# Deeper look-ahead for the second layer's one-hot matrices: built, transposed and copied further ahead of the group that uses them

A Trainium2 kernel in raw Bass, reviewed for correctness before it was run.

## The reference

~~~python
import numpy as np
import jax
import jax.numpy as jnp
def _softmax(x, axis=-1):
    return jax.nn.softmax(x, axis=axis)
def _gelu(x):
    return jax.nn.gelu(x, approximate=True)
def _silu(x):
    return jax.nn.silu(x)
def _sigmoid(x):
    return jax.nn.sigmoid(x)
def _layernorm(x, axis=-1, eps=1e-05):
    m = jnp.mean(x, axis=axis, keepdims=True)
    v = jnp.var(x, axis=axis, keepdims=True)
    return (x - m) / jnp.sqrt(v + eps)
def _scatter_add(tgt, idx, src, axis=0):
    return tgt.at[idx].add(src)
def _segment_sum(src, seg, n):
    return jax.ops.segment_sum(src, seg, n)
kernel_name = 'mk_gnn_resnorm_d2_gnn_r8_7e9587'
def setup_inputs(seed: int=0):
    np.random.seed(seed)
    _w = jnp.asarray
    def _rec_inputs():
        import jax
        import jax.numpy as jnp
        _gk = jax.random.key(seed)
        x = -0.0001006 + 1 * jax.random.normal(jax.random.fold_in(_gk, 1), (12500, 96), jnp.float32)
        _s = jax.random.randint(jax.random.fold_in(_gk, 2), (100000,), 0, 12500, jnp.int32)
        _d = jax.random.randint(jax.random.fold_in(_gk, 3), (100000,), 0, 12500, jnp.int32)
        _loop = jnp.arange(12500, dtype=jnp.int32)
        src = jnp.concatenate([_s, _d, _loop])
        dst = jnp.concatenate([_d, _s, _loop])
        _o = jnp.argsort(dst, stable=True)
        src = src[_o]
        dst = dst[_o]
        edge_attr_96 = 5.93493e-05 + 1.00006 * jax.random.normal(jax.random.fold_in(_gk, 12), (212500, 96), jnp.float32)
        return (x, src, dst, edge_attr_96)
    x, src, dst, edge_attr_96 = _rec_inputs()
    def _L0_gnn_setup():
        import jax, jax.numpy as jnp
        import numpy as np
        EPS = 1e-07
        BETA = 1.0
        key = jax.random.key(seed)
        k1, k2, k3, k4 = jax.random.split(key, 4)
        N, E, D_IN, D_OUT = (6250, 100000, 96, 96)
        feat = jax.random.normal(k1, (N, D_IN), dtype=jnp.float32)
        src = jax.random.randint(k2, (E,), 0, N, dtype=jnp.int32)
        dst = jax.random.randint(k3, (E,), 0, N, dtype=jnp.int32)
        W = jax.random.normal(k4, (D_IN, D_OUT), dtype=jnp.float32) / np.sqrt(D_IN)
        b = jnp.zeros((D_OUT,), dtype=jnp.float32)
        return {'feat': feat, 'src': src, 'dst': dst, 'W': W, 'b': b}
    _L0_gnn_all = _L0_gnn_setup()
    _L0_gnn_in = {k: v for k, v in _L0_gnn_all.items() if k in ('W', 'b')}
    del _L0_gnn_all
    def _L1_gnn_setup():
        import jax, jax.numpy as jnp
        import numpy as np
        N_NODES = 6250
        N_EDGES = 100000
        IN_DIM = 96
        NUM_HEADS = 8
        HEAD_DIM = IN_DIM // NUM_HEADS
        key = jax.random.key(seed)
        ks = jax.random.split(key, 11)
        s = 1.0 / np.sqrt(IN_DIM)
        return {'x': jax.random.normal(ks[0], (N_NODES, IN_DIM), dtype=jnp.float32), 'edge_index': jax.random.randint(ks[1], (2, N_EDGES), 0, N_NODES, dtype=jnp.int64), 'edge_attr': jax.random.normal(ks[2], (N_EDGES, IN_DIM), dtype=jnp.float32), 'Wq': jax.random.normal(ks[3], (IN_DIM, IN_DIM), dtype=jnp.float32) * s, 'bq': jax.random.normal(ks[4], (IN_DIM,), dtype=jnp.float32) * s, 'Wk': jax.random.normal(ks[5], (IN_DIM, IN_DIM), dtype=jnp.float32) * s, 'bk': jax.random.normal(ks[6], (IN_DIM,), dtype=jnp.float32) * s, 'We': jax.random.normal(ks[7], (IN_DIM, IN_DIM), dtype=jnp.float32) * s, 'be': jax.random.normal(ks[8], (IN_DIM,), dtype=jnp.float32) * s, 'Wv': jax.random.normal(ks[9], (IN_DIM, IN_DIM), dtype=jnp.float32) * s, 'bv': jax.random.normal(ks[10], (IN_DIM,), dtype=jnp.float32) * s}
    _L1_gnn_all = _L1_gnn_setup()
    _L1_gnn_in = {k: v for k, v in _L1_gnn_all.items() if k in ('Wq', 'bq', 'Wk', 'bk', 'We', 'be', 'Wv', 'bv')}
    del _L1_gnn_all
    return {'x': x, 'src': src, 'dst': dst, 'edge_attr_96': edge_attr_96, 'L0_gnn_W': _L0_gnn_in['W'], 'L0_gnn_b': _L0_gnn_in['b'], 'L1_gnn_Wq': _L1_gnn_in['Wq'], 'L1_gnn_bq': _L1_gnn_in['bq'], 'L1_gnn_Wk': _L1_gnn_in['Wk'], 'L1_gnn_bk': _L1_gnn_in['bk'], 'L1_gnn_We': _L1_gnn_in['We'], 'L1_gnn_be': _L1_gnn_in['be'], 'L1_gnn_Wv': _L1_gnn_in['Wv'], 'L1_gnn_bv': _L1_gnn_in['bv']}
def reference(x, src, dst, edge_attr_96, L0_gnn_W, L0_gnn_b, L1_gnn_Wq, L1_gnn_bq, L1_gnn_Wk, L1_gnn_bk, L1_gnn_We, L1_gnn_be, L1_gnn_Wv, L1_gnn_bv):
    import jax
    import jax.numpy as jnp
    def _L0_gnn_ref(feat, src, dst, W, b):
        import jax, jax.numpy as jnp
        import numpy as np
        EPS = 1e-07
        BETA = 1.0
        N = feat.shape[0]
        m = jax.nn.relu(feat[src]) + EPS
        logits = BETA * m
        seg_max = jax.ops.segment_max(logits, dst, num_segments=N)
        ex = jnp.exp(logits - seg_max[dst])
        denom = jax.ops.segment_sum(ex, dst, num_segments=N)
        a = ex / denom[dst]
        msg = jax.ops.segment_sum(a * m, dst, num_segments=N)
        feats = feat + msg
        return feats @ W + b
    def _L1_gnn_ref(x, edge_index, edge_attr, Wq, bq, Wk, bk, We, be, Wv, bv):
        import jax, jax.numpy as jnp
        import numpy as np
        N_NODES = 6250
        N_EDGES = 100000
        IN_DIM = 96
        NUM_HEADS = 8
        HEAD_DIM = IN_DIM // NUM_HEADS
        N = x.shape[0]
        H, D = (NUM_HEADS, HEAD_DIM)
        Q_h = (x @ Wq + bq).reshape(N, H, D)
        K_h = (x @ Wk + bk).reshape(N, H, D)
        V_h = (x @ Wv + bv).reshape(N, H, D)
        E = (edge_attr @ We + be).reshape(-1, H, D)
        src_idx = edge_index[0]
        dst_idx = edge_index[1]
        src = K_h[src_idx]
        dest = Q_h[dst_idx]
        score = src * dest / jnp.sqrt(jnp.asarray(D, x.dtype))
        score = score * E
        score = jnp.exp(jnp.clip(score.sum(-1, keepdims=True), -5.0, 5.0))
        msg = V_h[src_idx] * score
        wV = jax.ops.segment_sum(msg, dst_idx, num_segments=N)
        Z = jax.ops.segment_sum(score, dst_idx, num_segments=N)
        h_out = wV / (Z + 1e-06)
        return h_out.reshape(N, H * D)
    edge_index = jnp.stack([src, dst])
    x = _layernorm(x + _L0_gnn_ref(x, src, dst, L0_gnn_W, L0_gnn_b), axis=-1)
    x = _layernorm(x + _L1_gnn_ref(x, edge_index, edge_attr_96, L1_gnn_Wq, L1_gnn_bq, L1_gnn_Wk, L1_gnn_bk, L1_gnn_We, L1_gnn_be, L1_gnn_Wv, L1_gnn_bv), axis=-1)
    return x
_drawn_inputs = setup_inputs
def setup_inputs(seed=0):
    import zlib
    import numpy as np
    out = dict(_drawn_inputs(seed))
    spreads = {'L0_gnn_b': (0.0, 0.1)}
    factors = {}
    for name, (base, spread) in spreads.items():
        noise = np.random.default_rng([zlib.crc32(name.encode()), seed]).standard_normal(out[name].shape)
        drawn = base * np.exp(spread * noise) if base else spread * noise
        out[name] = jnp.asarray(drawn.astype(out[name].dtype))
    for name, factor in factors.items():
        out[name] = (out[name] * factor).astype(out[name].dtype)
    return out
~~~

## The kernel before

This version passed the check below.

Parts that the change does not touch are left out, as marked.

~~~python
from contextlib import ExitStack
import concourse.bass as bass
from concourse import mybir
from concourse.alu_op_type import AluOpType as ALU
FP32 = mybir.dt.float32
I32 = mybir.dt.int32
ACT = mybir.ActivationFunctionType
AX = mybir.AxisListType
DVE_ENGINE = mybir.EngineType.DVE
PE_ENGINE = mybir.EngineType.PE
POOL_ENGINE = mybir.EngineType.Pool
ACT_ENGINE = mybir.EngineType.Activation
SP_ENGINE = mybir.EngineType.SP
P = 128
NODES, EDGES, D, HEADS = 12500, 212500, 96, 8
HD = D // HEADS
NT = -(-NODES // P)
ET = -(-EDGES // P)
G = 4
NG = -(-ET // G)
TAIL_ROWS = -(-(EDGES - (ET - 1) * P) // 32) * 32
WIN = 64
CT = 4
CN = CT * P
FULL = -(-NT // CT) - 1
NC = FULL + min(2, NT - FULL * CT)
PER = -(-(CN * EDGES) // (NODES * G * P))
LAG = 4
RINGC = 4
RN = RINGC * CN
SW = RN + WIN
SLOTS = RINGC * CT
W0 = 2 * D
R0 = 8
R1 = 6
RO = 4
RE = 4
QA = 3
PACE = 3
XP = 7
XN = NT // XP
HV = HD + 1
W1 = HEADS * HV
KV = D + W1
TINY = 1e-37
LIMIT = 64.0
EPS_MSG, EPS_LN, EPS_Z, CLIP = 1e-7, 1e-5, 1e-6, 5.0
def tiles_of_group(g):
    return min(G, ET - g * G)
def first_tile(c):
    return c * CT if c <= FULL else NT - 1
def tiles_of_chunk(c):
    return min(CT, (NT if c == NC - 1 else NT - 1) - c * CT) if c <= FULL else 1
def last_group(c):
    if c < FULL:
        return min(PER * (c + 1) + (LAG if c < FULL - 1 else 0), NG - 1)
    return NG - 1 if c == NC - 1 else (NT - 1) * EDGES // (NODES * G)
WIDE = {"turn": 1, "copy": 2, "out": 3, "stats": 4, "root": 4, "norm": 6, "turn_x1": 7, "copy_x1": 7, "project": 8,
        "evict": 8, "turn1": 2, "quot1": 2, "stats1": 3, "norm1": 5, "root1": 5}
NEAR = {"turn": 0, "copy": 0, "out": 1, "stats": 2, "root": 1, "norm": 3, "turn_x1": 3, "copy_x1": 2, "project": 3,
# ... lines 61 to 65 left out
def build(nc, x, src_pt, dst_pt, first, ids, edge_t, w0, wqkv, we, out):
    ctx = ExitStack()
    with ctx:
        def sb(name, shape, dt=FP32):
            return ctx.enter_context(nc.sbuf_tensor(name, shape, dt))
        def ps(name, shape, dt=FP32):
            return ctx.enter_context(nc.psum_tensor(name, shape, dt))
        def sem(name):
            return ctx.enter_context(nc.semaphore(name))
        query = nc.dram_tensor("query", (NT * P + P, D), FP32, kind="Internal").ap()
        key_value = nc.dram_tensor("key_value", (NT * P, KV), FP32, kind="Internal").ap()
        state0 = nc.dram_tensor("state0", (NT * P, 3 * D), FP32, kind="Internal").ap()
        state1 = nc.dram_tensor("state1", (NT * P, W1), FP32, kind="Internal").ap()
        projection = nc.dram_tensor("projection", (P, D), FP32, kind="Internal").ap()
        x1 = sb("x1", [P, NT, D])
        sums0 = sb("sums0", [P, SLOTS * W0])
        sums1 = sb("sums1", [W1, SW])
        rows = sb("rows", [P, R1, G, KV])
        src_i = sb("src_i", [P, NG * G], I32)
        rel = sb("rel", [P, NG, G])
        lane = sb("lane", [P, NG, G])
        base = sb("base", [P, NG], I32)
        slot = sb("slot", [1, NG], I32)
        halves = sb("halves", [1, NG, 2], I32)
        done_to = sb("done_to", [P, (NG // PER + 2) * PER], I32)
        ahead = sb("ahead", [P, NG])
        ex = sb("ex", [P, 2, G, 2 * D])
        onehot = sb("onehot", [P, RO, G, P])
        onehot_t = sb("onehot_t", [P, 2, 2, P])
        ea = sb("ea", [D + 1, RE, G, P])
        qw = sb("qw", [P, RE, 2 * D])
        prod = sb("prod", [P, 2, G, D])
        score = sb("score", [P, 2, G, HEADS])
        vals = sb("vals", [P, 2, G, W1])
        merged = sb("merged", [P, CT, D])
        mt = sb("mt", [D + 1, CN])
        x1t = sb("x1t", [D + 1, CN])
        qkv = sb("qkv", [P, 2, CT, D + KV])
        ys = sb("ys", [P, CT, D])
        outs = sb("outs", [P, 2, CT, D])
        bn = sb("bn", [P, CT, 6])
        mv = sb("mv", [P, CT, 2])
        inv = sb("inv", [P, CT])
        warm = sb("warm", [1, 1])
        std = sb("std", [P, CT])
        zr = sb("zr", [P, CT, HEADS])
        iota_i = sb("iota_i", [P, P], I32)
        iota_w = sb("iota_w", [P, P])
        ident = sb("ident", [P, P])
        zeros = sb("zeros", [P, 3 * D])
        ones = sb("ones", [1, P])
        w0_sb = sb("w0_sb", [D + 1, D])
        wqkv_sb = sb("wqkv_sb", [D + 1, D + KV])
        we_sb = sb("we_sb", [D + 1, D])
        xmax = sb("xmax", [P, XP])
        both = sb("both", [P, 2])
        lim = sb("lim", [P, 4])
        top1 = sb("top1", [1, 4])
        gneg = sb("gneg", [P, 1])
        flag = sb("flag", [1, 1], I32)
        xr = rows[:, :, :, :].rearrange("p a b c -> p (a b c)")[:, 0:R0 * G * D].rearrange(
            "p (a b c) -> p a b c", b=G, c=D)
        dst_i = qkv[:, :, :, :].rearrange("p a b c -> p (a b c)")[:, 0:NG * G].bitcast(I32)
        line = qkv[0:1, :, :, :].rearrange("p a b c -> p (a b c)")
        e_ids = line[:, 0:2 * P].bitcast(I32)
        e_state, e_row, e_diff, e_query, e_proj, e_prod = (
            line[:, lo:hi] for lo, hi in ((3 * D, 6 * D), (6 * D, 6 * D + KV), (9 * D, 11 * D), (11 * D, 12 * D),
                                          (12 * D, 13 * D), (13 * D, 14 * D)))
        onehot1 = onehot[:, :, :, :].rearrange("p a b c -> p (a b c)")[:, 0:RO * G * WIN].rearrange(
            "p (a b c) -> p a b c", b=G, c=WIN)
        banks = ps("banks", [P, 8, 512])
        ps_sum0 = [banks[:, b, 0:W0] for b in range(2)]
        ps_lane = [banks[:, b, W0:W0 + P] for b in range(2)]
        ps_mt = banks[0:D, 2, :]
        ps_relu = [banks[:, 6 + b, 0:G * D].rearrange("p (a b) -> p a b", b=D) for b in range(2)]
        ps_y = banks[:, 2, 0:CT * D].rearrange("p (a b) -> p a b", b=D)
        ps_merged = banks[:, 3, 0:CT * D].rearrange("p (a b) -> p a b", b=D)
        ps_xt = banks[0:D, 3, :]
        ps_qkv = [banks[:, 4 + b, 0:D + KV] for b in range(2)]
        ps_misc = banks[:, 7, :]
        ps_e = [banks[:, b, 0:G * D] for b in range(2)]
        ps_q = [banks[:, 2 + b, 0:G * D] for b in range(2)]
        ps_t = banks[:, 4, 0:2 * P]
        ps_sum1 = [banks[0:W1, 5 + b, 0:WIN] for b in range(2)]
        ps_iota = [banks[:, 5 + b, WIN:2 * WIN] for b in range(2)]
        ps_exp = [banks[:, 5 + b, 2 * WIN:2 * WIN + G * HEADS].rearrange("p (a b) -> p a b", b=HEADS)
                  for b in range(2)]
        ps_z = banks[:, 7, 0:CT * W1].rearrange("p (a b) -> p a b", b=W1)
        s_src = [sem(f"s_src{b}") for b in range(2)]
        s_dst = sem("s_dst")
        s_x = [sem(f"s_x{b}") for b in range(XP)]
        s_w = sem("s_w")
# ... lines 158 to 201 left out
        s_oh1 = sem("s_oh1")
        s_tr1 = sem("s_tr1")
        s_oht = sem("s_oht")
        s_ee = sem("s_ee")
        s_qe = sem("s_qe")
        s_pk = sem("s_pk")
        s_pe = sem("s_pe")
# ... lines 209 to 265 left out
        def _(sp):
# ... lines 267 to 283 left out
            sp.dma_start(dst_i[:, :], dst_pt).then_inc(s_dst, 16)
            sp.dma_start(base[:, :], first.to_broadcast([P, NG])).then_inc(s_dst, 16)
            sp.dma_start(src_i[:, R0 * G:NG * G], src_pt[:, R0 * G:NG * G]).then_inc(s_src[1], 16)
            for b in range(XP):
# ... lines 288 to 317 left out
            with sp.If(1 - irregular(sp, SP_ENGINE)):
                def load_edges(g):
                    r, n = g % RE, tiles_of_group(g)
                    if g >= RE:
                        sp.wait_ge(s_ee, g - RE + 1)
                    sp.dma_start(ea[0:D, r, 0:n, :], edge_t[g].rearrange("c (k e) -> c k e", e=P)[:, 0:n, :]
                                 ).then_inc(s_ea[r], 16)
                def load_queries(g, node):
                    r = g % RE
                    if g >= RE:
                        sp.wait_ge(s_qe, g - RE + 1)
                    for half in range(2):
                        sp.dma_start(qw[half * WIN:(half + 1) * WIN, r, half * D:(half + 1) * D],
                                     query[bass.ds(node, WIN), :]).then_inc(s_qw[r], 16)
                for g in range(RE):
                    load_edges(g)
# ... lines 334 to 352 left out
            with sp.If(irregular(sp, SP_ENGINE)):
                flat0 = state0.rearrange("(k p) c -> p k c", p=P)
                flat1 = state1.rearrange("(k p) c -> p k c", p=P)
                sp.dma_start(flat0, zeros[:, :].unsqueeze(1).to_broadcast([P, NT, 3 * D])).then_inc(s_prep, 16)
                sp.dma_start(flat1, zeros[:, 0:W1].unsqueeze(1).to_broadcast([P, NT, W1])).then_inc(s_prep, 16)
                sp.wait_ge(s_prep, 32)
                edge_by_edge([(e_row[:, 0:D], x, "src"), (e_state, state0, "dst")], s_eids, s_load, s_new,
# ... lines 360 to 391 left out
        def _(pool):
            pool.iota(iota_i[:, :], pattern=[[1, P]], base=0, channel_multiplier=0).then_inc(s_const, 1)
            pool.memset(ident[:, :], 1.0).then_inc(s_const, 1)
            pool.wait_ge(s_const, 2)
            pool.affine_select(out=ident[:, :], in_=ident[:, :], compare_op=ALU.is_equal, fill=0.0,
                               base=0, pattern=[[-1, P]], channel_multiplier=1).then_inc(s_const, 1)
            pool.iota(done_to[:, :], pattern=[[CN, NG // PER + 2], [0, PER]], base=-CN,
# ... lines 399 to 401 left out
                pool.indirect_dma_start(
                    out=to[0:n, r, u, :], out_offset=None, in_=table,
                    in_offset=bass.IndirectOffsetOnAxis(ap=src_i[0:n, g * G + u:g * G + u + 1], axis=0)
                ).then_inc(s, 16)
            def gather(g, r, to, table, s):
                for u in range(tiles_of_group(g)):
                    gather_tile(g, u, r, to, table, s)
            pool.wait_ge(s_src[0], 16)
            for g in range(R0):
                gather(g, g, xr, x, s_row[g])
            pool.wait_ge(s_src[1], 16)
            with pool.If(1 - irregular(pool, POOL_ENGINE)):
                for g in range(R0, NG):
                    pool.wait_ge(s_sum, min(g - PACE, 2 * (g - R0)) + 1)
                    gather(g, g % R0, xr, x, s_row[g % R0])
                for b in range(2):
                    pool.wait_ge(s_kvw[b], 16 * ((NC + 1 - b) // 2))
                for g in range(NG):
                    if g < PACE:
                        gather(g, g % R1, rows, key_value, s_row1[g % R1])
                    else:
                        pool.wait_ge(s_sum1, g - PACE + 1)
                        gather_tile(g, 0, g % R1, rows, key_value, s_row1[g % R1])
                        marks = ((s_tr1, g - PACE + 3), (s_ee, g - PACE + 3), (s_qe, g - PACE + 3))
                        for u in range(1, tiles_of_group(g)):
                            s_mark, n_done = marks[u - 1]
                            pool.wait_ge(s_mark, n_done)
                            gather_tile(g, u, g % R1, rows, key_value, s_row1[g % R1])
                pool.nop(nofuse=True)
        @block.tensor
        def _(pe):
            pe.wait_ge(s_const, 4)
            pe.wait_ge(s_both, 2)
            for j in range(2):
                last = nc.tensor.transpose(ps_misc[0:1, j * P:(j + 1) * P], both[:, j:j + 1], ident[:, :])
            last.then_inc(s_flat, 1)
            pe.wait_ge(s_top, 1)
            pe.wait_ge(s_init, 1)
            nc.tensor.matmul(ps_misc[:, 2 * P:2 * P + 1], ones[:, :], top1[:, 2:3], start=True,
                             stop=True).then_inc(s_spread, 1)
            def turn_merged(c):
                pe.wait_ge(s_msg, c + 1)
                if c:
                    pe.wait_ge(s_yx, c)
                for u in range(tiles_of_chunk(c)):
                    last = nc.tensor.transpose(ps_mt[:, u * P:(u + 1) * P], merged[:, u, :], ident[:, :])
                last.then_inc(s_mtr, 1)
            def nodes_out(c):
# ... lines 450 to 452 left out
                for u in range(tiles_of_chunk(c)):
                    last = nc.tensor.matmul(ps_y[:, u, :], mt[:, u * P:(u + 1) * P], w0_sb[:, :], start=True, stop=True)
                last.then_inc(s_y, 1)
            def turn_nodes(c):
# ... lines 457 to 459 left out
                for u in range(tiles_of_chunk(c)):
                    last = nc.tensor.transpose(ps_xt[:, u * P:(u + 1) * P], x1[:, first_tile(c) + u, :], ident[:, :])
                last.then_inc(s_xtr, 1)
            def project_nodes(c):
                pe.wait_ge(s_x1t, c + 1)
                for u in range(tiles_of_chunk(c)):
                    k = first_tile(c) + u
                    if k >= 2:
                        pe.wait_ge(s_ev, k - 1)
                    nc.tensor.matmul(ps_qkv[k % 2], x1t[:, u * P:(u + 1) * P], wqkv_sb[:, :],
                                     start=True, stop=True).then_inc(s_qkv, 1)
            def turn_sums(c, n_added):
# ... lines 472 to 476 left out
                for u in range(tiles_of_chunk(c)):
                    lo = ring(c) + u * P
                    last = nc.tensor.transpose(ps_z[:, u, :], sums1[:, lo:lo + P], ident[0:W1, 0:W1])
                last.then_inc(s_z, 1)
            with pe.If(1 - irregular(pe, PE_ENGINE)):
                def sum_rows(g):
                    b, r, n = g % 2, g % RO, tiles_of_group(g)
                    pe.wait_ge(s_p, g + 1)
                    for u in range(n):
                        last = nc.tensor.matmul(ps_sum0[b], onehot[:, r, u, :], ex[:, b, u, :],
                                                start=u == 0, stop=u == n - 1)
                    last.then_inc(s_sum, 1)
# ... lines 489 to 496 left out
                        if stage(c, "project") == at:
                            project_nodes(c)
                for g in range(NG):
                    sum_rows(g)
                    node_stages(g - 1)
                for at in range(NG - 1, NG + 9):
                    node_stages(at)
                pe.wait_ge(s_add, NG)
                pe.wait_ge(s_norm, NC)
                pe.wait_ge(s_x1t, NC)
                pe.wait_ge(s_ev, NT)
                def edge_products(g):
                    b, r = g % 2, g % RE
                    pe.wait_ge(s_ea[r], 16 * (g // RE + 1))
                    for u in range(tiles_of_group(g)):
                        last = nc.tensor.matmul(ps_e[b][:, u * D:(u + 1) * D], ea[:, r, u, :], we_sb[:, :],
                                                start=True, stop=True)
                    last.then_inc(s_ee, 1)
                def query_rows(g):
                    b, r = g % 2, g % RE
                    pe.wait_ge(s_oht, g + 1)
                    pe.wait_ge(s_qw[r], 32 * (g // RE + 1))
                    for j in range(2):
                        last = nc.tensor.matmul(ps_q[b][:, 2 * j * D:2 * (j + 1) * D], onehot_t[:, b, j, :],
                                                qw[:, r, :], start=True, stop=True)
                    last.then_inc(s_qe, 1)
                def turn_onehot(g):
                    if g < 2:
                        pe.wait_ge(s_oh1, g + 1)
                    if g == 1:
                        pe.wait_ge(s_oht, g)
                    for j in range(2):
                        last = nc.tensor.transpose(
                            ps_t[:, j * P:(j + 1) * P],
                            onehot1[:, g % RO, 2 * j:2 * j + 2, :].rearrange("p a b -> p (a b)"), ident[:, :])
                    last.then_inc(s_tr1, 1)
                def sum_values(g):
                    b, n = g % 2, tiles_of_group(g)
                    pe.wait_ge(s_vals, g + 1)
                    for u in range(n):
                        last = nc.tensor.matmul(ps_sum1[b], vals[:, b, u, :], onehot1[:, g % RO, u, :],
                                                start=u == 0, stop=u == n - 1)
                    last.then_inc(s_sum1, 1)
                turn_onehot(0)
                edge_products(0)
                query_rows(0)
                turn_onehot(1)
                for g in range(NG):
                    if g + 1 < NG:
                        edge_products(g + 1)
                        query_rows(g + 1)
                    sum_values(g)
                    if g + 2 < NG:
                        turn_onehot(g + 2)
                    for c in range(NC):
                        if stage(c, "turn1") == g:
                            turn_sums(c, last_group(c) + 1)
                for c in range(NC):
                    if stage(c, "turn1") >= NG:
                        turn_sums(c, last_group(c) + 1)
                pe.nop(nofuse=True)
            with pe.If(irregular(pe, PE_ENGINE)):
                for c in range(NC):
                    turn_merged(c)
                    nodes_out(c)
                    turn_nodes(c)
                    project_nodes(c)
                with pe.Fori(0, NG * G) as t:
                    pe.wait_ge(s_tin1, t * 16 + 16)
                    nc.tensor.matmul(ps_e[0][:, 0:D], ea[:, 0, 0, :], we_sb[:, :], start=True,
                                     stop=True).then_inc(s_proj, 1)
                for c in range(NC):
                    pe.wait_ge(s_back1, 16 * (c + 1))
                    turn_sums(c, 0)
                pe.nop(nofuse=True)
        @block.scalar
        def _(act):
            def copy_merged(c):
                n = tiles_of_chunk(c) * P
                act.wait_ge(s_mtr, c + 1)
                if c:
                    act.wait_ge(s_y, c)
                nc.scalar.copy(mt[0:D, 0:n], ps_mt[:, 0:n]).then_inc(s_mt, 1)
            def root(c):
                n = tiles_of_chunk(c)
# ... lines 582 to 585 left out
            def copy_turned(c):
                n = tiles_of_chunk(c) * P
                act.wait_ge(s_xtr, c + 1)
                if c:
                    act.wait_ge(s_qkv, first_tile(c))
                nc.scalar.copy(x1t[0:D, 0:n], ps_xt[:, 0:n]).then_inc(s_x1t, 1)
            def copy_projected(c, n):
                if c >= 2:
                    act.wait_ge(s_kvw[c % 2], 16 * (c // 2))
                    act.wait_ge(s_qrw[c % 2], 16 * (c // 2))
                for u in range(n):
                    k = first_tile(c) + u
                    act.wait_ge(s_qkv, k + 1)
                    nc.scalar.copy(qkv[:, c % 2, u, :], ps_qkv[k % 2]).then_inc(s_ev, 1)
            def root1(c):
                n = tiles_of_chunk(c)
# ... lines 602 to 605 left out
            with act.If(1 - irregular(act, ACT_ENGINE)):
# ... lines 607 to 613 left out
                    b, n = g % 2, tiles_of_group(g)
                    act.wait_ge(s_relu, g + 1)
                    nc.scalar.activation(ex[:, b, 0:n, 0:D], ps_relu[b][:, 0:n, :], ACT.Exp,
                                         bias=gneg[:, :]).then_inc(s_exp, 1)
                def node_stages(at):
                    for c in range(NC):
                        if stage(c, "copy") == at:
                            copy_merged(c)
                        if stage(c, "root") == at:
                            root(c)
                        if stage(c, "copy_x1") == at:
                            copy_turned(c)
                        if stage(c, "evict") == at:
                            copy_projected(c, tiles_of_chunk(c) - (c == NC - 1))
                act.wait_ge(s_gneg, 1)
                for g in range(NG):
                    relu_rows(g)
                    exp_rows(g)
                    node_stages(g - 2)
                for at in range(NG - 2, NG + 9):
                    node_stages(at)
                def copy_onehot(g):
                    act.wait_ge(s_tr1, g + 1)
                    nc.scalar.copy(onehot_t[:, g % 2, :, :].rearrange("p a b -> p (a b)"), ps_t).then_inc(s_oht, 1)
                def exp_scores(g):
                    b, n = g % 2, tiles_of_group(g)
                    act.wait_ge(s_clip, g + 1)
                    nc.scalar.activation(ps_exp[b][:, 0:n, :], score[:, b, 0:n, :], ACT.Exp).then_inc(s_exp1, 1)
                copy_onehot(0)
                copy_onehot(1)
                for g in range(NG):
                    exp_scores(g)
                    if g + 2 < NG:
                        copy_onehot(g + 2)
                    for c in range(NC):
                        if stage(c, "root1") == g:
                            root1(c)
                for c in range(NC):
                    if stage(c, "root1") >= NG:
                        root1(c)
                act.nop(nofuse=True)
            with act.If(irregular(act, ACT_ENGINE)):
                with act.Fori(0, NG * G * P) as n:
                    act.wait_ge(s_diff, n + 1)
                    nc.scalar.activation(e_diff, e_diff, ACT.Exp).then_inc(s_eexp, 1)
                for c in range(NC):
                    copy_merged(c)
# ... lines 661 to 663 left out
                with act.Fori(0, NG * G) as t:
                    act.wait_ge(s_proj, t + 1)
                    nc.scalar.copy(prod[:, 0, 0, :], ps_e[0][:, 0:D]).then_inc(s_pcp, 1)
                    with act.Fori(0, P) as u:
                        act.wait_ge(s_clip1, t * P + u + 1)
# ... lines 669 to 673 left out
        def _(dve):
# ... lines 675 to 679 left out
            V = nc.vector
# ... lines 681 to 689 left out
            V.memset(both[:, :], 0.0)
            V.memset(onehot[:, :, :, :], 0.0).then_inc(s_init, 1)
            every = sums0[:, :].rearrange("p (k c) -> p k c", c=W0)
            V.memset(every[:, :, 0:D], TINY)
# ... lines 694 to 697 left out
            dve.wait_ge(s_dst, 32)
            first_node = base[:, :].unsqueeze(2).to_broadcast([P, NG, G])
            V.tensor_scalar(slot[:, :], base[0:1, :], RN - 1, None, ALU.bitwise_and)
            half = V.tensor_scalar(halves[:, :, 0], base[0:1, :], WIN, None, ALU.add)
            V.tensor_scalar(lane[:, :, :].rearrange("p a b -> p (a b)").bitcast(I32), dst_i[:, :], P - 1, None,
                            ALU.bitwise_and)
# ... lines 704 to 710 left out
            link(V.tensor_tensor(rel[:, :, :], dst_i[:, :].rearrange("p (g k) -> p g k", k=G), first_node,
                                 ALU.subtract))
            V.tensor_copy(lane[:, :, :], lane[:, :, :].bitcast(I32))
            V.tensor_scalar(halves[:, :, 1], base[0:1, :], 7, SLOTS - 1, ALU.arith_shift_right, ALU.bitwise_and)
            link(V.tensor_scalar(halves[:, :, 0], halves[:, :, 0], 7, SLOTS - 1, ALU.arith_shift_right,
                                 ALU.bitwise_and))
            V.tensor_scalar(halves[:, :, :], halves[:, :, :], W0, None, ALU.mult)
            V.tensor_reduce(lim[:, 0:1], rel[:, :, :], AX.XY, ALU.max)
            V.tensor_reduce(lim[:, 1:2], rel[:, :, :], AX.XY, ALU.min)
            V.tensor_reduce(lim[:, 2:3], ahead[:, :], AX.X, ALU.max)
            link(V.tensor_reduce(lim[:, 3:4], ahead[:, :], AX.X, ALU.min))
            V.tensor_scalar(lim[:, 0:1], lim[:, 0:1], float(WIN - 1), None, ALU.is_gt)
            V.tensor_scalar(lim[:, 1:2], lim[:, 1:2], 0.0, None, ALU.is_lt)
            V.tensor_scalar(lim[:, 2:3], lim[:, 2:3], float(RN - WIN - CN), None, ALU.is_gt)
            link(V.tensor_scalar(lim[:, 3:4], lim[:, 3:4], 0.0, None, ALU.is_lt))
            dve.wait_ge(s_init, 1)
            V.tensor_reduce(both[:, 1:2], lim[:, :], AX.X, ALU.max).then_inc(s_both, 1)
            def make_onehot0(g):
                n = tiles_of_group(g)
                V.tensor_tensor(onehot[:, g % RO, 0:n, :], ps_lane[(g + 1) % 2].unsqueeze(1).to_broadcast([P, n, P]),
                                lane[:, g, 0:n].unsqueeze(2).to_broadcast([P, n, P]), ALU.is_equal).then_inc(s_oh, 1)
            def make_onehot1(g):
                n = tiles_of_group(g)
                V.tensor_tensor(onehot1[:, g % RO, 0:n, :], ps_iota[g % 2].unsqueeze(1).to_broadcast([P, n, WIN]),
                                rel[:, g, 0:n].unsqueeze(2).to_broadcast([P, n, WIN]), ALU.is_equal).then_inc(s_oh1, 1)
            for b in range(XP):
                dve.wait_ge(s_x[b], 16)
                last = V.tensor_reduce(xmax[:, b:b + 1], x1[:, b * XN:(b + 1) * XN, :], AX.XY, ALU.max)
            link(last)
            V.tensor_reduce(both[:, 0:1], xmax[:, :], AX.X, ALU.max).then_inc(s_both, 1)
            dve.wait_ge(s_flat, 1)
            link(V.tensor_reduce(top1[:, 0:2], ps_misc[0:1, 0:2 * P].rearrange("p (a b) -> p a b", b=P), AX.X, ALU.max))
            V.tensor_scalar(top1[:, 2:3], top1[:, 0:1], 0.0, -1.0, ALU.max, ALU.mult).then_inc(s_top, 1)
            link(V.tensor_scalar(top1[:, 3:4], top1[:, 0:1], LIMIT, None, ALU.is_gt))
            V.tensor_tensor(flag[:, :], top1[:, 3:4], top1[:, 1:2], ALU.max).then_inc(s_flag, 1)
            dve.wait_ge(s_spread, 1)
            V.tensor_copy(gneg[:, :], ps_misc[:, 2 * P:2 * P + 1]).then_inc(s_gneg, 1)
            def scale_weights():
                dve.wait_ge(s_w, 64)
                V.tensor_scalar(wqkv_sb[:, 0:D], wqkv_sb[:, 0:D], float(HD) ** -0.5, None, ALU.mult).then_inc(s_wi, 1)
            def messages(c):
                n = tiles_of_chunk(c)
                total, weighted = slots(c, n)[:, :, 0:D], slots(c, n)[:, :, D:W0]
                to = merged[:, 0:n, :]
                held = ps_merged[:, 0:n, :]
                if c:
                    dve.wait_ge(s_mtr, c)
# ... lines 758 to 790 left out
            def quotients(c):
# ... lines 792 to 801 left out
                V.tensor_tensor(ys[:, 0:n, :].rearrange("p k (h d) -> p k h d", d=HD),
                                z[:, :, :, 0:HD],
                                zr[:, 0:n, :].unsqueeze(3).to_broadcast([P, n, HEADS, HD]), ALU.mult).then_inc(s_quot, 1)
                dve.wait_ge(s_quot, c + 1)
                V.tensor_tensor(ys[:, 0:n, :], ys[:, 0:n, :], x1[:, first_tile(c):first_tile(c) + n, :], ALU.add).then_inc(s_res, 1)
# ... lines 807 to 828 left out
            with dve.If(1 - irregular(dve, DVE_ENGINE)):
# ... lines 830 to 834 left out
                def add_rows(g, low, high):
# ... lines 836 to 838 left out
                    else:
                        dve.wait_ge(s_zero, 1)
                    acc = sums0[0:WIN, bass.ds(low, W0)]
                    V.tensor_tensor(acc, acc, ps_sum0[g % 2][0:WIN, :], ALU.add)
                    acc = sums0[WIN:P, bass.ds(high, W0)]
                    V.tensor_tensor(acc, acc, ps_sum0[g % 2][WIN:P, :], ALU.add).then_inc(s_add, 1)
                def copy_projected_end():
                    c, u, k = NC - 1, tiles_of_chunk(NC - 1) - 1, NT - 1
# ... lines 847 to 886 left out
                def key_products(g):
                    b, r, n = g % 2, g % R1, tiles_of_group(g)
                    dve.wait_ge(s_row1[r], 16 * G * (g // R1) + 16 * n)
                    dve.wait_ge(s_qe, g + 1)
                    V.tensor_tensor(prod[:, b, 0:n, :], rows[:, r, 0:n, 0:D],
                                    ps_q[b][:, 0:n * D].rearrange("p (a b) -> p a b", b=D), ALU.mult).then_inc(s_pk, 1)
                def weigh_values(g):
                    b, r, n = g % 2, g % R1, tiles_of_group(g)
                    dve.wait_ge(s_exp1, g + 1)
                    V.tensor_tensor(vals[:, b, 0:n, :].rearrange("p a (h e) -> p a h e", e=HV),
                                    rows[:, r, 0:n, D:KV].rearrange("p a (h e) -> p a h e", e=HV),
                                    ps_exp[b][:, 0:n, :].unsqueeze(3).to_broadcast([P, n, HEADS, HV]),
                                    ALU.mult).then_inc(s_vals, 1)
                def edge_scores(g):
# ... lines 901 to 904 left out
                def add_values(g, at):
# ... lines 906 to 908 left out
                    else:
                        dve.wait_ge(s_zero1, 1)
                    acc = sums1[:, bass.ds(at, WIN)]
                    V.tensor_tensor(acc, acc, ps_sum1[g % 2], ALU.add).then_inc(s_add1, 1)
                def head_sums(g):
                    b, n = g % 2, tiles_of_group(g)
# ... lines 915 to 921 left out
                                    ALU.min).then_inc(s_clip, 1)
                def fold_ring1(c):
                    dve.wait_ge(s_add1, last_group(c) + 1)
                    link(V.tensor_tensor(sums1[:, 0:WIN], sums1[:, 0:WIN], sums1[:, RN:SW], ALU.add))
                    V.memset(sums1[:, RN:SW], 0.0).then_inc(s_fold1, 1)
                def out_stages(at):
                    for c in range(NC):
                        if last_group(c) == at and wraps(c):
                            fold_ring1(c)
                        if stage(c, "quot1") == at:
                            quotients(c)
                        if stage(c, "stats1") == at:
                            out_stats(c)
                        if stage(c, "norm1") == at:
                            out_norm(c)
                dve.wait_ge(s_sum, NG)
                dve.wait_ge(s_norm, NC)
                dve.wait_ge(s_ev, NT)
                for b in range(2):
                    V.tensor_copy(ps_iota[b], iota_w[:, 0:WIN]).then_inc(s_iota, 1)
                dve.wait_ge(s_iota, 2)
                make_onehot1(0)
                make_onehot1(1)
                for g in range(NG + 1):
                    if g < NG:
                        key_products(g)
                        edge_scores(g)
                        head_sums(g)
                    if g + 2 < NG:
                        make_onehot1(g + 2)
                    if g < NG:
                        clip_scores(g)
                        weigh_values(g)
                    if g:
                        if (g - 1) % 4 == 0:
                            cols = group_values(DVE_ENGINE, slot, g - 1, RN - 1)
                        add_values(g - 1, cols[(g - 1) % 4])
                        out_stages(g - 1)
                for at in range(NG, NG + 6):
                    out_stages(at)
                V.memset(lim[:, 0:1], 0.0)
            with dve.If(irregular(dve, DVE_ENGINE)):
                top, weight, weighted = (e_state[:, k * D:(k + 1) * D] for k in range(3))
                m = e_row[:, 0:D]
                scale_weights()
                with dve.Fori(0, NG * G * P) as n:
                    dve.wait_ge(s_load, n * 32 + 32)
                    V.tensor_scalar(m, m, 0.0, EPS_MSG, ALU.max, ALU.add).then_inc(s_one, 1)
                    dve.wait_ge(s_one, n * 5 + 1)
                    V.tensor_tensor(e_prod, top, m, ALU.max).then_inc(s_one, 1)
                    dve.wait_ge(s_one, n * 5 + 2)
                    V.tensor_tensor(e_diff[:, 0:D], top, e_prod, ALU.subtract).then_inc(s_one, 1)
                    V.tensor_tensor(e_diff[:, D:2 * D], m, e_prod, ALU.subtract).then_inc(s_diff, 1)
# ... lines 975 to 994 left out
                with dve.Fori(0, NG * G * P) as n:
# ... lines 996 to 1004 left out
                    V.tensor_tensor(e_row[:, D:KV].rearrange("p (h e) -> p h e", e=HV),
                                    e_row[:, D:KV].rearrange("p (h e) -> p h e", e=HV),
                                    e_score.unsqueeze(2).to_broadcast([1, HEADS, HV]), ALU.mult).then_inc(s_one1, 1)
                    dve.wait_ge(s_one1, n * 4 + 4)
                    V.tensor_tensor(e_state[:, 0:W1], e_state[:, 0:W1], e_row[:, D:KV], ALU.add).then_inc(s_new1, 1)
# ... lines 1010 to 1016 left out
def kernel(x, src, dst, edge_attr_96, L0_gnn_W, L0_gnn_b, L1_gnn_Wq, L1_gnn_bq, L1_gnn_Wk, L1_gnn_bk,
# ... lines 1018 to 1042 left out
    aps = [nc.dram_tensor(k, v.shape, mybir.dt.from_np(v.dtype), kind="ExternalInput").ap()
           for k, v in arrays.items()]
    out = nc.dram_tensor("out", (P, NT, D), FP32, kind="ExternalOutput").ap()
# ... lines 1046 to 1049 left out
~~~

## The change

In the second layer, the one-hot matrix of a group now runs three groups ahead of use instead of two, so that the transposes and the query matmuls wait less on VectorE. The one-hot ring `onehot1` grows to eight slots inside the `onehot` buffer it already shares. The transposed copy `onehot_t` gets three slots. The tensor engine now waits on `s_oht` before each reuse of the single PSUM transpose buffer, and the gather pacing mark on `s_tr1` moves up by one to match.

~~~diff
--- before.py
+++ after.py
@@ -33,8 +33,10 @@
 W0 = 2 * D
 R0 = 8
 R1 = 6
 RO = 4
+RO1 = 8
+RT1 = 3
 RE = 4
 QA = 3
 PACE = 3
 XP = 7
@@ -90,9 +92,9 @@
         done_to = sb("done_to", [P, (NG // PER + 2) * PER], I32)
         ahead = sb("ahead", [P, NG])
         ex = sb("ex", [P, 2, G, 2 * D])
         onehot = sb("onehot", [P, RO, G, P])
-        onehot_t = sb("onehot_t", [P, 2, 2, P])
+        onehot_t = sb("onehot_t", [P, RT1, 2, P])
         ea = sb("ea", [D + 1, RE, G, P])
         qw = sb("qw", [P, RE, 2 * D])
         prod = sb("prod", [P, 2, G, D])
         score = sb("score", [P, 2, G, HEADS])
@@ -130,9 +132,9 @@
         e_ids = line[:, 0:2 * P].bitcast(I32)
         e_state, e_row, e_diff, e_query, e_proj, e_prod = (
             line[:, lo:hi] for lo, hi in ((3 * D, 6 * D), (6 * D, 6 * D + KV), (9 * D, 11 * D), (11 * D, 12 * D),
                                           (12 * D, 13 * D), (13 * D, 14 * D)))
-        onehot1 = onehot[:, :, :, :].rearrange("p a b c -> p (a b c)")[:, 0:RO * G * WIN].rearrange(
+        onehot1 = onehot[:, :, :, :].rearrange("p a b c -> p (a b c)")[:, 0:RO1 * G * WIN].rearrange(
             "p (a b c) -> p a b c", b=G, c=WIN)
         banks = ps("banks", [P, 8, 512])
         ps_sum0 = [banks[:, b, 0:W0] for b in range(2)]
         ps_lane = [banks[:, b, W0:W0 + P] for b in range(2)]
@@ -421,9 +423,9 @@
                         gather(g, g % R1, rows, key_value, s_row1[g % R1])
                     else:
                         pool.wait_ge(s_sum1, g - PACE + 1)
                         gather_tile(g, 0, g % R1, rows, key_value, s_row1[g % R1])
-                        marks = ((s_tr1, g - PACE + 3), (s_ee, g - PACE + 3), (s_qe, g - PACE + 3))
+                        marks = ((s_tr1, g - PACE + 4), (s_ee, g - PACE + 3), (s_qe, g - PACE + 3))
                         for u in range(1, tiles_of_group(g)):
                             s_mark, n_done = marks[u - 1]
                             pool.wait_ge(s_mark, n_done)
                             gather_tile(g, u, g % R1, rows, key_value, s_row1[g % R1])
@@ -516,39 +518,40 @@
                     b, r = g % 2, g % RE
                     pe.wait_ge(s_oht, g + 1)
                     pe.wait_ge(s_qw[r], 32 * (g // RE + 1))
                     for j in range(2):
-                        last = nc.tensor.matmul(ps_q[b][:, 2 * j * D:2 * (j + 1) * D], onehot_t[:, b, j, :],
+                        last = nc.tensor.matmul(ps_q[b][:, 2 * j * D:2 * (j + 1) * D], onehot_t[:, g % RT1, j, :],
                                                 qw[:, r, :], start=True, stop=True)
                     last.then_inc(s_qe, 1)
                 def turn_onehot(g):
-                    if g < 2:
+                    if g < 3:
                         pe.wait_ge(s_oh1, g + 1)
-                    if g == 1:
+                    if g:
                         pe.wait_ge(s_oht, g)
                     for j in range(2):
                         last = nc.tensor.transpose(
                             ps_t[:, j * P:(j + 1) * P],
-                            onehot1[:, g % RO, 2 * j:2 * j + 2, :].rearrange("p a b -> p (a b)"), ident[:, :])
+                            onehot1[:, g % RO1, 2 * j:2 * j + 2, :].rearrange("p a b -> p (a b)"), ident[:, :])
                     last.then_inc(s_tr1, 1)
                 def sum_values(g):
                     b, n = g % 2, tiles_of_group(g)
                     pe.wait_ge(s_vals, g + 1)
                     for u in range(n):
-                        last = nc.tensor.matmul(ps_sum1[b], vals[:, b, u, :], onehot1[:, g % RO, u, :],
+                        last = nc.tensor.matmul(ps_sum1[b], vals[:, b, u, :], onehot1[:, g % RO1, u, :],
                                                 start=u == 0, stop=u == n - 1)
                     last.then_inc(s_sum1, 1)
                 turn_onehot(0)
                 edge_products(0)
                 query_rows(0)
                 turn_onehot(1)
+                turn_onehot(2)
                 for g in range(NG):
                     if g + 1 < NG:
                         edge_products(g + 1)
                         query_rows(g + 1)
                     sum_values(g)
-                    if g + 2 < NG:
-                        turn_onehot(g + 2)
+                    if g + 3 < NG:
+                        turn_onehot(g + 3)
                     for c in range(NC):
                         if stage(c, "turn1") == g:
                             turn_sums(c, last_group(c) + 1)
                 for c in range(NC):
@@ -633,9 +636,9 @@
                 for at in range(NG - 2, NG + 9):
                     node_stages(at)
                 def copy_onehot(g):
                     act.wait_ge(s_tr1, g + 1)
-                    nc.scalar.copy(onehot_t[:, g % 2, :, :].rearrange("p a b -> p (a b)"), ps_t).then_inc(s_oht, 1)
+                    nc.scalar.copy(onehot_t[:, g % RT1, :, :].rearrange("p a b -> p (a b)"), ps_t).then_inc(s_oht, 1)
                 def exp_scores(g):
                     b, n = g % 2, tiles_of_group(g)
                     act.wait_ge(s_clip, g + 1)
                     nc.scalar.activation(ps_exp[b][:, 0:n, :], score[:, b, 0:n, :], ACT.Exp).then_inc(s_exp1, 1)
@@ -730,9 +733,9 @@
                 V.tensor_tensor(onehot[:, g % RO, 0:n, :], ps_lane[(g + 1) % 2].unsqueeze(1).to_broadcast([P, n, P]),
                                 lane[:, g, 0:n].unsqueeze(2).to_broadcast([P, n, P]), ALU.is_equal).then_inc(s_oh, 1)
             def make_onehot1(g):
                 n = tiles_of_group(g)
-                V.tensor_tensor(onehot1[:, g % RO, 0:n, :], ps_iota[g % 2].unsqueeze(1).to_broadcast([P, n, WIN]),
+                V.tensor_tensor(onehot1[:, g % RO1, 0:n, :], ps_iota[g % 2].unsqueeze(1).to_broadcast([P, n, WIN]),
                                 rel[:, g, 0:n].unsqueeze(2).to_broadcast([P, n, WIN]), ALU.is_equal).then_inc(s_oh1, 1)
             for b in range(XP):
                 dve.wait_ge(s_x[b], 16)
                 last = V.tensor_reduce(xmax[:, b:b + 1], x1[:, b * XN:(b + 1) * XN, :], AX.XY, ALU.max)
@@ -941,15 +944,16 @@
                     V.tensor_copy(ps_iota[b], iota_w[:, 0:WIN]).then_inc(s_iota, 1)
                 dve.wait_ge(s_iota, 2)
                 make_onehot1(0)
                 make_onehot1(1)
+                make_onehot1(2)
                 for g in range(NG + 1):
                     if g < NG:
                         key_products(g)
                         edge_scores(g)
                         head_sums(g)
-                    if g + 2 < NG:
-                        make_onehot1(g + 2)
+                    if g + 3 < NG:
+                        make_onehot1(g + 3)
                     if g < NG:
                         clip_scores(g)
                         weigh_values(g)
                     if g:
~~~

## The check

The check is the build for the chip, then a run in the instruction-level simulator with its race detector on. The run must end, and the outputs must be finite and agree with the reference within bounds. The ways it can end:

A. it passes
B. a data race: two accesses to the same memory (SBUF, PSUM or DRAM) that nothing orders, a PSUM bank conflict among them
C. a semaphore race: a wait that different increments can meet, or an increment or clear that is not ordered with a wait and can change what the wait sees
D. deadlock or hang: instructions wait on each other for ever, whether the build finds the cycle, the simulator stops, or the run times out
E. NaN or inf turns up in an output or on the way
F. wrong values: finite, but they differ from the reference by more than the check allows
G. a read of memory that was never written or still holds another tile's data, or an access out of bounds
H. the build refuses the kernel: no space, an operand or instruction that the hardware rules do not allow, or a check of the builder such as low-precision accumulation
I. the chip stops the program with an error

## The review, before the run

Constants: NG = 416, the last group has one tile, and PACE = 3.

**PSUM banks 5 and 6 (least trust).** Each of these banks holds three things: `ps_sum1[b]` (columns 0–63), `ps_iota[b]` (64–127) and `ps_exp[b]` (128–159). PE writes the first, VectorE reads all three, and ScalarE writes the third. The Trainium skill's PSUM page says two engines on one bank and quadrant collide even at disjoint columns, so whole banks need ordering.

`make_onehot1(g)` still reads `ps_iota[g % 2]`, but its caller moved.
- Before: trip g ran `make_onehot1(g + 2)` and read bank 5 + g%2. The previous user, `sum_values(g-2)`, was closed by `add_values(g-2)` in trip g-1. The next PE writer, `sum_values(g)`, waits for `weigh_values(g)`, which comes later on VectorE. The running `sum_values(g-1)` used the other bank.
- Now: trip g runs `make_onehot1(g + 3)` and reads bank 5 + (g+1)%2. That is the bank `sum_values(g-1)` writes.

Looking for an order between those two:
- PE starts `sum_values(g-1)` on `pe.wait_ge(s_vals, g + 1)` with its own index, so it may start once `weigh_values(g-1)` ends in VectorE trip g-1.
- VectorE next learns of its end in `add_values(g-1)`, at the end of trip g and after the one-hot build.
- In between, `key_products(g)` waits for `s_qe` ≥ g+1, but `query_rows(g)` is issued before `sum_values(g-1)` on PE.
- The row gather behind `s_row1` waits for `s_sum1` ≥ g-2, which is `sum_values(g-3)`, and for marks that PE reaches before `sum_values(g-1)`.
- The elided waits of `edge_scores` and `head_sums` concern products and have no evident need for `s_sum1`.

Example: in trip 1, `make_onehot1(4)` reads bank 5 on 128 partitions while `sum_values(0)` may write bank 5 on partitions 0–103. This repeats for g = 1 to 412. Three VectorE operations usually separate the two in time, so values would probably survive, but no semaphore orders them. `make_onehot0` shows the parity being chosen on purpose: `ps_lane[(g + 1) % 2]`. The new distance is odd and needs the same shift.

**`ps_exp`.** `exp_scores(g-1)` shares the newly read bank but finished before `weigh_values(g-1)`. Safe.

**`onehot1`.** 8·4·64 = 2048 columns, exactly RO·G·P. Trip g overwrites the slot of group g-5; `add_values(g-2)` in trip g-1 already waited past its readers. The upper half is reused from layer one only after `dve.wait_ge(s_sum, NG)`. Safe.

**One-hot ready for the transpose.** `turn_onehot(g+3)` has no `s_oh1` wait beyond group 2. `sum_values(g)` waits for `weigh_values(g)`, which follows `make_onehot1(g+3)` on VectorE. Safe.

**`ps_t`, bank 4.** `if g: pe.wait_ge(s_oht, g)` holds each transpose until the previous copy is out. Safe.

**`onehot_t`.** `copy_onehot(g)` overwrites the slot of g-3. It waits for `turn_onehot(g)`, which PE issues after `query_rows(g-2)`. Safe.

**Deadlock.** PE trip g needs `copy_onehot(g+2)`, which follows `exp_scores(g)` and needs `turn_onehot(g+2)` from PE trip g-1. There is no cycle. `turn_onehot(2)` before the loop needs only the two preloop copies and the preloop build `make_onehot1(2)`.

**Gather marks.** `s_tr1` ≥ g+1 means `turn_onehot(g)`, issued in PE trip g-3, the same place as the old mark. The largest value asked is 415 at g = 414; 416 increments arrive. The last group has one tile and uses no marks.

**Tail and space.** Group 415 transposes three stale, finite sub-slots that nothing uses. SBUF grows by 1 KiB to about 168 kB per partition and fits.

**Numerics.** Both iota copies hold the same values and the arithmetic is unchanged.

The likely first failure is the unordered bank sharing between the VectorE one-hot read and the PE value sum. It would escape only if the check looks at byte overlap, or at overlap in simulated time.

Chances: A 0.20, B 0.71, C 0.02, D 0.03, E 0.01, F 0.01, G 0.01, H 0.01, I 0.00.

Forecast: B.

## The result

The version failed with a data race.

~~~text
PsumBankConflict: PSUM bank conflict (core 0): DVE READ(banks) and the earlier PE WRITE(banks) both use PSUM bank 5, partitions 0-31, and nothing orders them: the earlier instruction is PE instruction #2078 and engine DVE is only synchronized with PE instructions through #2074. Two engines may not access one 2048-byte PSUM bank within the same 32-partition quadrant at the same time, reads included and whether or not their bytes overlap (here partitions 0-103 on PE and 0-127 on DVE): the bank is one single-ported RAM per partition and the hardware does not arbitrate. On trn2 the NEFF runs to completion and NRT reports TRAINIUM_NC_ERROR_TYPE_PSUM_COLLISION (NRT_EXEC_COMPLETED_WITH_ERR, code 1004), a colliding read can return corrupted data and a colliding Activation or DVE write is mostly dropped; measured for every pairing of a PE write, an Activation read or write and a DVE read or write in one block, clean across quadrants and across banks. Order the two with a semaphore wait, or put them on different banks. (neuron-cc's scheduler fences such pairs, in a pass concourse does not run; Tile serializes the accesses to each PSUM bank.)
Prior Instruction I-20559 :  PE Matmult out=[dt.float32@banks_set+2560:[[4096, 104], [1, 64]]] in=[dt.float32@onehot_set+192:[[2048, 128], [1, 64]], dt.float32@vals_set+312:[[832, 128], [1, 104]]] start_tensor_calc=False stop_tensor_calc=True tile_size=(128, 128) tile_position=(0, 0)  update:S[s_sum1]++1
Current Instruction I-43317 : DVE TensorTensor out=[dt.float32@onehot_set+1024:[[2048, 128], [1, 256]]] in=[dt.float32@banks_set+2624:[[4096, 128], [0, 4], [1, 64]], dt.float32@rel_set+16:[[1664, 128], [1, 4], [0, 64]]] op=AluOpType.is_equal  update:S[s_oh1]++1
~~~

## The repair

A later version passed the same check. Against the failing version:

~~~diff
--- before.py
+++ after.py
@@ -728,19 +728,19 @@
             link(V.tensor_scalar(lim[:, 3:4], lim[:, 3:4], 0.0, None, ALU.is_lt))
             dve.wait_ge(s_init, 1)
             V.tensor_reduce(both[:, 1:2], lim[:, :], AX.X, ALU.max).then_inc(s_both, 1)
             def make_onehot0(g):
                 n = tiles_of_group(g)
                 V.tensor_tensor(onehot[:, g % RO, 0:n, :], ps_lane[(g + 1) % 2].unsqueeze(1).to_broadcast([P, n, P]),
                                 lane[:, g, 0:n].unsqueeze(2).to_broadcast([P, n, P]), ALU.is_equal).then_inc(s_oh, 1)
             def make_onehot1(g):
                 n = tiles_of_group(g)
-                V.tensor_tensor(onehot1[:, g % RO1, 0:n, :], ps_iota[g % 2].unsqueeze(1).to_broadcast([P, n, WIN]),
+                V.tensor_tensor(onehot1[:, g % RO1, 0:n, :], ps_iota[(g + 1) % 2].unsqueeze(1).to_broadcast([P, n, WIN]),
                                 rel[:, g, 0:n].unsqueeze(2).to_broadcast([P, n, WIN]), ALU.is_equal).then_inc(s_oh1, 1)
             for b in range(XP):
                 dve.wait_ge(s_x[b], 16)
                 last = V.tensor_reduce(xmax[:, b:b + 1], x1[:, b * XN:(b + 1) * XN, :], AX.XY, ALU.max)
             link(last)
             V.tensor_reduce(both[:, 0:1], xmax[:, :], AX.X, ALU.max).then_inc(s_both, 1)
             dve.wait_ge(s_flat, 1)
             link(V.tensor_reduce(top1[:, 0:2], ps_misc[0:1, 0:2 * P].rearrange("p (a b) -> p a b", b=P), AX.X, ALU.max))
             V.tensor_scalar(top1[:, 2:3], top1[:, 0:1], 0.0, -1.0, ALU.max, ALU.mult).then_inc(s_top, 1)
~~~

## Why

**What changed.** `make_onehot1(g)` compares against `ps_iota[g % 2]`, which lies at columns 64–127 of bank 5 + g%2. The same bank holds `ps_sum1[b]` at columns 0–63, which `sum_values` writes from PE. The parity was left as it was, while the call moved from `make_onehot1(g + 2)` to `make_onehot1(g + 3)`.

At distance two, trip g on VectorE read bank 5 + g%2. At distance three it reads bank 5 + (g+1)%2, the bank of `sum_values(g-1)`.

**Why nothing orders the two.** `sum_values(g-1)` may start once `weigh_values(g-1)` has raised `s_vals` to g, which VectorE does in trip g-1. VectorE collects that sum in `add_values(g - 1, ...)`, at the end of trip g. The build of group g+3 stands between those two points.

The only wait on PE in the shown lines ahead of the build in trip g is `dve.wait_ge(s_qe, g + 1)`, which covers `query_rows(g)`. PE issues that in its trip g-1, before `sum_values(g-1)`. The gathers behind `s_row1` have waited for `s_sum1` ≥ g-2, which is `sum_values(g-3)`, and for marks (`s_tr1` ≥ g+1, `s_ee` ≥ g, `s_qe` ≥ g) that PE reaches before its trip g-1; for g below 3 they wait for none of these.

**The message, decoded.**
- The VectorE write is at `onehot_set+1024`. A slot is 4·64 = 256 columns, so this is slot 4. The operand `rel_set+16` is 4 groups of 4, so the group is 4: `make_onehot1(4)`, called in trip 1.
- It reads `banks_set+2624` = 5·512 + 64, which is `ps_iota[0]` in bank 5.
- The PE write is at 2560 = 5·512, `ps_sum1[0]`. Its inputs are `onehot_set+192` (slot 0, u = 3) and `vals_set+312` (b = 0, u = 3), and it increments `s_sum1`. That is the last matmul of `sum_values(0)`.
- VectorE is synchronized through PE #2074 and the matmul is #2078. `sum_values(0)` has four matmuls. If waits are not counted, #2074 is the last matmul of `query_rows(1)`, the one that `key_products(1)` waits for.

Trip 0 is clean because it reads bank 6 and no second-layer sum has run yet. The same pattern holds for every trip from 1 to 412; the tool reports the first.

**The repair.** One expression changes: `ps_iota[g % 2]` becomes `ps_iota[(g + 1) % 2]`. Trip g now reads bank 5 + (g+4)%2, which is bank 5 + g%2 again.
- The last writer there, `sum_values(g-2)`, was collected by `add_values(g-2)` in trip g-1.
- The next PE writer, `sum_values(g)`, needs `weigh_values(g)`, which follows the build on VectorE.
- The next ScalarE writer, `exp_scores(g)`, needs `clip_scores(g)`, which also follows it.

The three builds before the trips read banks 6, 5, 6 before any second-layer sum exists.

This is a cure. The accesses go back under orderings that already existed, and no wait was added. Both `ps_iota` halves are copied from the same `iota_w`, so the values do not change.

The rest of the change stays in the passing version: the `RO1` and `RT1` rings, the wider `s_oh1` and `s_oht` waits in `turn_onehot`, and the `s_tr1` mark. None of it caused this fault. Waiting for `s_sum1` ≥ g before the build would also give an order, at the price of a possible stall (not run).

**Not settled.** The report does not show whether the two instructions would overlap in time on any trip. The waits inside the omitted lines of `edge_scores` and `head_sums` are not visible, though the tool's "only synchronized … through #2074" shows that they do not help in trip 1.

## On a chip

Yes, whenever the two overlap in time. The Trainium skill's page "PSUM — Partial Sum Buffer" reports a TensorE write against a VectorE read on one bank and quadrant as measured: error status 1004 and mostly wrong data for the read, even at disjoint columns, which here could corrupt the one-hot matrix. How often the timing would make them meet is not shown.

## The review in hindsight

The review named the cause and the letter. The deciding step was to treat the bank, rather than the column range, as the thing that needs order, and then recompute the parity for the new distance: "bank 5 + (g+1)%2. That is the bank `sum_values(g-1)` writes." It then went through the shown VectorE waits ahead of the build in trip g and found that `s_qe` covers PE only up to the point before that sum. Its example, `make_onehot1(4)` against `sum_values(0)` in bank 5, partitions 0–103, is the pair the tool reported, and its proposed parity shift is the repair.

One timing claim rests on nothing shown: "Three VectorE operations usually separate the two in time, so values would probably survive". No durations were worked out. The count of three fits the three calls of trip 1, if each issues one operation (their bodies are partly omitted); in later trips `add_values(g-2)` also lies between.

## What to carry to other kernels

When a look-ahead distance changes, recompute every index that depends on the parity or modulus of the group, including those of constant operands that are only read. A PSUM bank chosen by `g % 2` changes sides when the distance goes from even to odd. List everything that lives in each bank, at whatever columns, and for each pair of engines find the semaphore that orders them at the new distance. A wait on an earlier instruction of the same engine does not cover a later one.
